# A change to a kernel

A Trainium2 kernel in Tile for eight cores. Each change is traced through the code before it is run; then its result is given, and at the end why.

## The reference

~~~python
import numpy as np
import jax
import jax.numpy as jnp
def _softmax(x, axis=-1):
    return jax.nn.softmax(x, axis=axis)
def _gelu(x):
    return jax.nn.gelu(x, approximate=True)
def _silu(x):
    return jax.nn.silu(x)
def _sigmoid(x):
    return jax.nn.sigmoid(x)
def _layernorm(x, axis=-1, eps=1e-05):
    m = jnp.mean(x, axis=axis, keepdims=True)
    v = jnp.var(x, axis=axis, keepdims=True)
    return (x - m) / jnp.sqrt(v + eps)
def _scatter_add(tgt, idx, src, axis=0):
    return tgt.at[idx].add(src)
def _segment_sum(src, seg, n):
    return jax.ops.segment_sum(src, seg, n)
kernel_name = 'mk_seq_preln_d1_jaxref_r4_6f2c23'
def setup_float32(seed: int=0):
    np.random.seed(seed)
    _w = jnp.asarray
    def _L0_attn_setup():
        import jax, jax.numpy as jnp
        import numpy as np
        B, T, D = (2, 512, 256)
        H = 16
        DH = D // H
        EPS = 1e-06
        def _feature_map(x):
            return jax.nn.elu(x) + 1.0
        key = jax.random.key(0)
        ks = jax.random.split(key, 9)
        s = 0.02
        return {'x': jax.random.normal(ks[0], (B, T, D), dtype=jnp.float32), 'Wq': jax.random.normal(ks[1], (D, D), dtype=jnp.float32) * s, 'bq': jnp.zeros((D,), dtype=jnp.float32), 'Wk': jax.random.normal(ks[2], (D, D), dtype=jnp.float32) * s, 'bk': jnp.zeros((D,), dtype=jnp.float32), 'Wv': jax.random.normal(ks[3], (D, D), dtype=jnp.float32) * s, 'bv': jnp.zeros((D,), dtype=jnp.float32), 'Wo': jax.random.normal(ks[4], (D, D), dtype=jnp.float32) * s, 'bo': jnp.zeros((D,), dtype=jnp.float32)}
    _L0_attn_in = _L0_attn_setup()
    def _L0_ffn_setup():
        import jax, jax.numpy as jnp
        import numpy as np
        D_MODEL = 256
        HIDDEN = 256
        NUM_EXPERTS = 8
        TOP_K = 2
        key = jax.random.key(0)
        ks = jax.random.split(key, 10)
        s = 0.02
        return {'x': jax.random.normal(ks[0], (2, 512, D_MODEL), dtype=jnp.float32), 'gate_w': jax.random.normal(ks[1], (NUM_EXPERTS, D_MODEL), dtype=jnp.float32) * s, 'up_w': jax.random.normal(ks[2], (NUM_EXPERTS, D_MODEL, HIDDEN), dtype=jnp.float32) * s, 'up_b': jnp.zeros((NUM_EXPERTS, HIDDEN), dtype=jnp.float32), 'down_w': jax.random.normal(ks[3], (NUM_EXPERTS, HIDDEN, D_MODEL), dtype=jnp.float32) * s, 'down_b': jnp.zeros((NUM_EXPERTS, D_MODEL), dtype=jnp.float32), 'sh_up_w': jax.random.normal(ks[4], (D_MODEL, HIDDEN), dtype=jnp.float32) * s, 'sh_up_b': jnp.zeros((HIDDEN,), dtype=jnp.float32), 'sh_down_w': jax.random.normal(ks[5], (HIDDEN, D_MODEL), dtype=jnp.float32) * s, 'sh_down_b': jnp.zeros((D_MODEL,), dtype=jnp.float32)}
    _L0_ffn_in = _L0_ffn_setup()
    _d = {'L0_attn_x': _L0_attn_in['x'], 'L0_attn_Wq': _L0_attn_in['Wq'], 'L0_attn_bq': _L0_attn_in['bq'], 'L0_attn_Wk': _L0_attn_in['Wk'], 'L0_attn_bk': _L0_attn_in['bk'], 'L0_attn_Wv': _L0_attn_in['Wv'], 'L0_attn_bv': _L0_attn_in['bv'], 'L0_attn_Wo': _L0_attn_in['Wo'], 'L0_attn_bo': _L0_attn_in['bo'], 'L0_ffn_gate_w': _L0_ffn_in['gate_w'], 'L0_ffn_up_w': _L0_ffn_in['up_w'], 'L0_ffn_up_b': _L0_ffn_in['up_b'], 'L0_ffn_down_w': _L0_ffn_in['down_w'], 'L0_ffn_down_b': _L0_ffn_in['down_b'], 'L0_ffn_sh_up_w': _L0_ffn_in['sh_up_w'], 'L0_ffn_sh_up_b': _L0_ffn_in['sh_up_b'], 'L0_ffn_sh_down_w': _L0_ffn_in['sh_down_w'], 'L0_ffn_sh_down_b': _L0_ffn_in['sh_down_b']}
    _x0 = _d['L0_attn_x']
    _d['L0_attn_x'] = jax.random.normal(jax.random.fold_in(jax.random.key(0), 1), (2, 2048, 256), dtype=_x0.dtype)
    del _x0
    return _d
def reference_float32(L0_attn_x, L0_attn_Wq, L0_attn_bq, L0_attn_Wk, L0_attn_bk, L0_attn_Wv, L0_attn_bv, L0_attn_Wo, L0_attn_bo, L0_ffn_gate_w, L0_ffn_up_w, L0_ffn_up_b, L0_ffn_down_w, L0_ffn_down_b, L0_ffn_sh_up_w, L0_ffn_sh_up_b, L0_ffn_sh_down_w, L0_ffn_sh_down_b):
    def _L0_attn_ref(x, Wq, bq, Wk, bk, Wv, bv, Wo, bo):
        import jax, jax.numpy as jnp
        import numpy as np
        B, T, D = (2, 512, 256)
        H = 16
        DH = D // H
        EPS = 1e-06
        def _feature_map(x):
            return jax.nn.elu(x) + 1.0
        b, t, d = x.shape
        q = (x @ Wq.T + bq).reshape(b, t, H, DH).transpose(0, 2, 1, 3)
        k = (x @ Wk.T + bk).reshape(b, t, H, DH).transpose(0, 2, 1, 3)
        v = (x @ Wv.T + bv).reshape(b, t, H, DH).transpose(0, 2, 1, 3)
        q = _feature_map(q)
        k = _feature_map(k)
        kv = jnp.einsum('bhtd,bhte->bhtde', k, v)
        kv_cum = jnp.cumsum(kv, axis=2)
        numerator = jnp.einsum('bhtd,bhtde->bhte', q, kv_cum)
        k_cum = jnp.cumsum(k, axis=2)
        denominator = jnp.einsum('bhtd,bhtd->bht', q, k_cum)
        denominator = jnp.maximum(denominator, EPS)[..., None]
        out = numerator / denominator
        out = out.transpose(0, 2, 1, 3).reshape(b, t, d)
        return out @ Wo.T + bo
    def _L0_ffn_ref(x, gate_w, up_w, up_b, down_w, down_b, sh_up_w, sh_up_b, sh_down_w, sh_down_b):
        import jax, jax.numpy as jnp
        import numpy as np
        D_MODEL = 256
        HIDDEN = 256
        NUM_EXPERTS = 8
        TOP_K = 2
        b, s, d = x.shape
        xf = x.reshape(-1, d)
        shared = jax.nn.silu(x @ sh_up_w + sh_up_b) @ sh_down_w + sh_down_b
        logits = xf @ gate_w.T
        scores = jax.nn.softmax(logits, axis=-1)
        topk_w, topk_i = jax.lax.top_k(scores, TOP_K)
        topk_w = topk_w / (topk_w.sum(axis=-1, keepdims=True) + 1e-20)
        comb = (jax.nn.one_hot(topk_i, NUM_EXPERTS, dtype=xf.dtype) * topk_w[..., None]).sum(axis=1)
        h = jnp.einsum('nd,edh->neh', xf, up_w) + up_b
        h = jax.nn.silu(h)
        ye = jnp.einsum('neh,ehd->ned', h, down_w) + down_b
        y = jnp.einsum('ned,ne->nd', ye, comb).reshape(b, s, d)
        return y + shared
    x = L0_attn_x
    x = x + _L0_attn_ref(_layernorm(x, axis=-1), L0_attn_Wq, L0_attn_bq, L0_attn_Wk, L0_attn_bk, L0_attn_Wv, L0_attn_bv, L0_attn_Wo, L0_attn_bo)
    x = x + _L0_ffn_ref(_layernorm(x, axis=-1), L0_ffn_gate_w, L0_ffn_up_w, L0_ffn_up_b, L0_ffn_down_w, L0_ffn_down_b, L0_ffn_sh_up_w, L0_ffn_sh_up_b, L0_ffn_sh_down_w, L0_ffn_sh_down_b)
    return x
_drawn_inputs = setup_float32
def setup_float32(seed=0):
    import zlib
    import numpy as np
    out = dict(_drawn_inputs(seed))
    spreads = {'L0_attn_bq': (0.0, 2.0),
     'L0_attn_bk': (0.0, 2.0),
     'L0_attn_bv': (0.0, 0.1),
     'L0_attn_bo': (0.0, 0.1),
     'L0_ffn_up_b': (0.0, 0.683),
     'L0_ffn_down_b': (0.0, 0.1),
     'L0_ffn_sh_up_b': (0.0, 0.475),
     'L0_ffn_sh_down_b': (0.0, 0.1)}
    factors = {'L0_attn_Wq': 22.239, 'L0_attn_Wk': 8.0, 'L0_attn_Wv': 7.22}
    for name, (base, spread) in spreads.items():
        noise = np.random.default_rng([zlib.crc32(name.encode()), seed]).standard_normal(out[name].shape)
        drawn = base * np.exp(spread * noise) if base else spread * noise
        out[name] = jnp.asarray(drawn.astype(out[name].dtype))
    for name, factor in factors.items():
        out[name] = (out[name] * factor).astype(out[name].dtype)
    return out
def setup_inputs():
    return {k: jnp.asarray(v).astype(jnp.bfloat16) for k, v in setup_float32(0).items()}
def reference(**inputs):
    out = reference_float32(**{k: v.astype(jnp.float32) for k, v in inputs.items()})
    return jax.tree.map(lambda v: v.astype(jnp.bfloat16), out)
~~~

## The kernel

This version passes the check below. Lines that stand in the diff are not repeated here, as marked.

~~~python
import concourse.bass as bass
from concourse import mybir
from concourse.libnrt import PhysicalAddress, get_dma_mask_from_physical, logical_to_physical_core_id
AF = mybir.ActivationFunctionType
OP = mybir.AluOpType
AX = mybir.AxisListType
F32 = mybir.dt.float32
BF16 = mybir.dt.bfloat16
P = 128
NT = 4
GROUP = [list(range(8))]
def input_shard_spec():
    return {"L0_attn_x": ("core_a", ("core_b", "hbm"), None)}
def kernel(tc, ins, outs):
    nc = tc.nc
    x = ins["L0_attn_x"]
    out = outs[0]
    with (
        tc.sbuf_pool(name="const", bufs=1) as cp,
        tc.sbuf_pool(name="work", bufs=2) as wp,
        tc.psum_pool(name="psum", bufs=1) as pp,
    ):
        def psum(shape, dtype, tag, bufs, name=None):
            return pp.tile(shape, dtype, tag=tag, bufs=bufs, name=name or tag)
        x_sb = cp.tile([P, NT, 256], BF16, name="x_sb")
        xv = x[:, :, :].rearrange("b (t p) d -> p (b t) d", p=P)
        w_sb = {nm: cp.tile([P, 2, 256], BF16, name="ld_" + nm) for nm in ("Wk", "Wv", "Wq", "Wo")}
        def load_w(eng, nm):
            eng.dma_start(out=w_sb[nm][:], in_=ins["L0_attn_" + nm][:, :].rearrange("(o p) d -> p o d", p=P))
# ... lines 30 to 44 stand in the diff
        gate_sb = cp.tile([8, 256], BF16, name="gate_sb")
        nc.sync.dma_start(out=gate_sb[:], in_=ins["L0_ffn_gate_w"][:, :])
        up_sb = cp.tile([P, 9, 2, 256], BF16, name="up_sb")
# ... lines 48 to 55 stand in the diff
            nc.sync.dma_start(out=up_sb[:, 2 * g:2 * g + 2],
                              in_=ins["L0_ffn_up_w"][2 * g:2 * g + 2].rearrange("e (k p) h -> p e k h", p=P))
            nc.sync.dma_start(out=dn_sb[:, 2 * g:2 * g + 2],
                              in_=ins["L0_ffn_down_w"][2 * g:2 * g + 2].rearrange("e (k p) h -> p e k h", p=P))
        ident = cp.tile([P, P], BF16, name="ident")
        nc.gpsimd.memset(ident[:], 0.0)
        nc.gpsimd.affine_select(out=ident[:], in_=ident[:], compare_op=OP.not_equal, fill=1.0,
# ... lines 63 to 69 stand in the diff
            for i, t in enumerate(tiles):
# ... lines 71 to 78 stand in the diff
                nc.vector.tensor_scalar(out=dst[:, t, :], in0=src[:, t, :], scalar1=mv[:, i, 0:1],
# ... lines 80 to 87 stand in the diff
                                base=0, pattern=[[0, 2], [-16, 8], [0, 17]], channel_multiplier=1)
        nc.gpsimd.affine_select(out=bd[:], in_=bd[:], compare_op=OP.is_ge, fill=0.0,
                                base=15, pattern=[[0, 2], [16, 8], [0, 17]], channel_multiplier=-1)
        va = cp.tile([P, NT, 16, 17], BF16, name="va")
        nc.gpsimd.memset(va[:, :, :, 16:17], 1.0)
        cmask = cp.tile([P, 4, P], BF16, name="cmask")
        nc.gpsimd.memset(cmask[:], 1.0)
        nc.gpsimd.affine_select(out=cmask[:], in_=cmask[:], compare_op=OP.is_ge, fill=0.0,
                                base=0, pattern=[[0, 4], [1, P]], channel_multiplier=-1)
        wtab = cp.tile([P, 8, 8], F32, name="wtab")
        nc.gpsimd.memset(wtab[:], 0.0)
        for me in range(8):
            b0 = 4 * (me // 4)
            if me > b0:
                nc.gpsimd.memset(wtab[:, me, b0:me], 1.0)
        pid = nc.gpsimd.partition_id()
        wsel = cp.tile([P, 8], F32, name="wsel")
        nc.gpsimd.tensor_copy(wsel[:].unsqueeze(1), wtab[:, bass.ds(pid, 1), :])
# ... lines 106 to 120 stand in the diff
            for o in range(2):
                for i in range(2):
                    nc.tensor.transpose(ps[:, i, o * P:(o + 1) * P], w_sb[nm][:, o, i * P:(i + 1) * P], ident[:])
            evac(out=wT[nm][:], in_=ps[:])
        def x_transpose(src, dst, hb, tag, bufs, evac):
            ps = psum([P, 2, 256], BF16, tag, bufs)
            for i in range(2):
                for d in range(2):
                    nc.tensor.transpose(ps[:, d, i * P:(i + 1) * P], src[:, 2 * hb + i, d * P:(d + 1) * P], ident[:])
            evac(out=dst[:, :, hb * 256:(hb + 1) * 256], in_=ps[:])
        w_transpose("Wk", "sc", 2, nc.scalar.copy)
        w_transpose("Wv", "sc", 2, nc.scalar.copy)
        ln_apply(x_sb, [0, 1], xn, *lnA)
        x_transpose(xn, xT, 0, "tr", 1, nc.scalar.copy)
        ln_apply(x_sb, [2, 3], xn, *lnB)
        x_transpose(xn, xT, 1, "mm", 2, nc.vector.tensor_copy)
        biasT = cp.tile([P, 22], F32, name="biasT")
        ps = psum([P, 22], BF16, "tr", 1)
        nc.tensor.transpose(ps[:], brow[:], ident[0:22, 0:22])
# ... lines 140 to 147 stand in the diff
            zs = []
            for m in range(2):
                ps = psum([P, 512], F32, "mm", 2)
                zs.append(ps)
# ... lines 152 to 174 stand in the diff
            for i in range(2):
                for m in range(2):
# ... lines 177 to 183 stand in the diff
                nc.tensor.matmul(st[:, m], lhsT=ktok[:, t, m, :], rhs=va[:, t, m * 8:(m + 1) * 8, :],
                                 start=(t == 0 and m == 0), stop=(t == NT - 1), skip_group_check=True)
            if t < NT - 1:
                nc.vector.tensor_tensor(out=S[:, t + 1], in0=st[:], in1=bd[:], op=OP.mult)
        tot = cp.tile([P, 2, 8, 17], F32, name="tot")
        nc.vector.tensor_tensor(out=tot[:], in0=st[:], in1=bd[:], op=OP.mult)
        red = cp.tile([P, 2, 17], F32, name="red")
        nc.vector.tensor_reduce(out=red[:], in_=tot[:].rearrange("p m h e -> p m e h"), axis=AX.X, op=OP.add)
        every = cp.tile([P, 8, 34], F32, name="every")
        with tc.collective(replica_groups=GROUP, shared_outs=[every[:]], sems=1) as cc:
            (recv,) = cc.sems
            inc = cc.remote_dma_broadcast_einops(every[:], red[:].rearrange("p m e -> p (m e)"),
                                                 remote_sem=recv, repeat="R p f -> S p R f")
            cc.wait_inc(recv, inc, acquire=[every[:]])
        eo = cp.tile([P, 2], F32, name="eo")
        nc.vector.tensor_reduce(out=eo[:, 0:1], in_=bd[:, 0, 0:8:2, 0], axis=AX.X, op=OP.add)
        nc.vector.tensor_reduce(out=eo[:, 1:2], in_=bd[:, 0, 1:8:2, 0], axis=AX.X, op=OP.add)
        qk("Wq", phq, 0)
# ... lines 202 to 208 stand in the diff
            for j in range(4):
                sc = psum([P, 2, 2, P], F32, "sc" if j % 2 else "mm", 2)
                for m in range(2):
                    nc.tensor.matmul(sc[:, m], lhsT=phk[32 * j:32 * j + 32, m, t * P:(t + 1) * P],
                                     rhs=qm[32 * j:32 * j + 32, m, t], start=True, stop=True)
                scv = sc[:].rearrange("p m o q -> p (m o) q")
                if j % 2 == 0:
                    nc.vector.tensor_tensor(out=pT[:, t, j], in0=scv, in1=cmask[:], op=OP.mult)
                else:
                    nc.scalar.copy(out=pT[:, t, j], in_=scv)
                    nc.gpsimd.affine_select(out=pT[:, t, j], in_=pT[:, t, j], compare_op=OP.is_ge, fill=0.0,
                                            base=0, pattern=[[0, 4], [1, P]], channel_multiplier=-1)
        Sx = cp.tile([P, 2, 8, 17], BF16, name="Sx")
        def prefix():
            pre = cp.tile([P, 34, 8], F32, name="pre")
            nc.vector.tensor_tensor(out=pre[:], in0=every[:].rearrange("p r f -> p f r"),
                                    in1=wsel[:].unsqueeze(1).broadcast_to([P, 34, 8]), op=OP.mult)
# ... lines 226 to 237 stand in the diff
            if t > 0:
                for m in range(2):
                    nc.tensor.matmul(acc[:, m * 8:(m + 1) * 8, :], lhsT=phq[:, m, t * P:(t + 1) * P], rhs=S[:, t, m],
                                     start=first, stop=False, skip_group_check=True)
                    first = False
            for j in range(4):
                for m in range(2):
                    for o in range(2):
                        h = m * 8 + 2 * j + o
                        nc.tensor.matmul(acc[:, h, :], lhsT=pT[:, t, j, m * 2 + o, :], rhs=va[:, t, h, :],
                                         start=first, stop=False, skip_group_check=True)
                        first = False
            for m in range(2):
                nc.tensor.matmul(acc[:, m * 8:(m + 1) * 8, :], lhsT=phq[:, m, t * P:(t + 1) * P], rhs=Sx[:, m],
                                 start=False, stop=True, skip_group_check=True)
            den = wp.tile([P, 16], F32, name="den")
            nc.vector.tensor_scalar(out=den[:], in0=acc[:, :, 16], scalar1=1e-6, scalar2=None, op0=OP.max)
            nc.vector.reciprocal(out=den[:], in_=den[:])
            at = wp.tile([P, 16, 16], BF16, name="at")
            nc.vector.tensor_tensor(out=at[:], in0=acc[:, :, 0:16],
                                    in1=den[:].unsqueeze(2).broadcast_to([P, 16, 16]), op=OP.mult)
            return at
        def wo(t, at):
            atf = at[:].rearrange("p h e -> p (h e)")
            ps = psum([P, 2, P], BF16, "tr", 1)
            for d in range(2):
                nc.tensor.transpose(ps[:, d, :], atf[:, d * P:(d + 1) * P], ident[:])
            aT = wp.tile([P, 2, P], BF16, name="aT")
            nc.scalar.copy(out=aT[:], in_=ps[:])
            po = psum([P, 256], F32, "acc", 2)
            for ki in range(2):
                nc.tensor.matmul(po[:], lhsT=aT[:, ki, :], rhs=wT["Wo"][:, ki, :], start=(ki == 0), stop=(ki == 1))
            nc.vector.tensor_tensor(out=x1[:, t], in0=po[:], in1=xb[:, t], op=OP.add)
        def chain(hb):
            tiles = [2 * hb, 2 * hb + 1]
            ats = []
            for t in tiles:
                ats.append(attn(t))
                yield "attn"
# ... lines 277 to 283 stand in the diff
            yield "x2T"
            lg = psum([P, 2, 8], F32, "tr", 1)
            for i, t in enumerate(tiles):
                for ki in range(2):
                    nc.tensor.matmul(lg[:, i], lhsT=x2T[:, ki, t * P:(t + 1) * P], rhs=gT[:, ki, :],
                                     start=(ki == 0), stop=(ki == 1))
            mx = wp.tile([P, 2, 8], F32, name="mx")
            ix = wp.tile([P, 2, 8], mybir.dt.uint32, name="ix")
            ixf = wp.tile([P, 2, 2], F32, name="ixf")
            th = wp.tile([P, 2, 8], F32, name="th")
            ex = wp.tile([P, 2, 8], F32, name="ex")
            ssum = wp.tile([P, 2], F32, name="ssum")
            w12 = wp.tile([P, 2, 2], F32, name="w12")
            c2 = wp.tile([P, 2, 8], F32, name="c2")
            for i in range(2):
                nc.vector.max(out=mx[:, i], in_=lg[:, i])
            nc.vector.tensor_tensor(out=th[:], in0=mx[:], in1=mx[:, :, 0:1].broadcast_to([P, 2, 8]), op=OP.subtract)
            nc.scalar.activation(out=th[:], in_=th[:], func=AF.Tanh, scale=0.5)
            for i in range(2):
                nc.vector.max_index(out=ix[:, i], in_max=mx[:, i], in_values=lg[:, i])
            nc.vector.tensor_copy(ixf[:], ix[:, :, 0:2])
            nc.vector.tensor_scalar(out=ex[:], in0=th[:], scalar1=-1.0, scalar2=1.0, op0=OP.mult, op1=OP.add)
            nc.vector.reciprocal(out=ex[:], in_=ex[:])
            nc.vector.scalar_tensor_tensor(out=ex[:], in0=th[:], scalar=1.0, in1=ex[:], op0=OP.add, op1=OP.mult)
            nc.vector.tensor_reduce(out=ssum[:], in_=ex[:], axis=AX.X, op=OP.add)
            nc.vector.scalar_tensor_tensor(out=ssum[:], in0=ssum[:], scalar=1e-20, in1=ex[:, :, 1], op0=OP.mult, op1=OP.add)
            nc.vector.tensor_tensor(out=ssum[:], in0=ssum[:], in1=ex[:, :, 0], op=OP.add)
            nc.vector.reciprocal(out=ssum[:], in_=ssum[:])
            nc.vector.tensor_tensor(out=w12[:], in0=ex[:, :, 0:2], in1=ssum[:].unsqueeze(2).broadcast_to([P, 2, 2]), op=OP.mult)
            for i, t in enumerate(tiles):
                nc.vector.tensor_scalar(out=c2[:, i], in0=iota8[:], scalar1=ixf[:, i, 0:1], scalar2=w12[:, i, 0:1],
                                        op0=OP.is_equal, op1=OP.mult)
                nc.vector.tensor_scalar(out=ex[:, i], in0=iota8[:], scalar1=ixf[:, i, 1:2], scalar2=w12[:, i, 1:2],
# ... lines 317 to 391 stand in the diff
        ps = psum([P, 2, 8], BF16, "tr", 1)
        for i in range(2):
# ... lines 394 to 422 stand in the diff
                r = arm.logical % 8
                p0 = logical_to_physical_core_id((arm.logical - r) % 128, arm.node_id_4, trn_type="TRN2")
                if r == 0:
                    tot_inc = 0
                    for q in range(1, 8):
                        pq = logical_to_physical_core_id((arm.logical - r) % 128 + q, arm.node_id_4, trn_type="TRN2")
                        tot_inc += bin(get_dma_mask_from_physical(pq, arm.pa.phys)).count("1")
                    cc.wait_entry_barrier(synchronizes=[gath])
                    cc.wait_inc(recv, tot_inc, acquire=[gath])
                else:
# ... lines 433 to 448 stand in the diff
~~~

## The check

Each version is built for the chip and then run in the instruction-level simulator with its race detector on. The run must end, and the outputs must be finite and agree with the reference within bounds. A version can fail by a data race, a semaphore race, a deadlock, NaN or inf, wrong values, a read of memory that it has not written, or a refusal by the build. The simulator fills memory that was never written with NaN and refuses most reads of bytes that still belong to an earlier tile. Tile gives a tile its slot at its first write; tiles of one tag take their slots in the order in which the code first writes them, while other ready work may be reordered; a deadlock over slots is found when the kernel is built.

## Change 1, to the kernel above

~~~diff
--- before.py
+++ after.py
@@ -30,15 +30,15 @@
         nc.sync.dma_start(out=x_sb[:, 0:2, :], in_=xv[:, 0:2, :])
         nc.scalar.dma_start(out=x_sb[:, 2:4, :], in_=xv[:, 2:4, :])
         load_w(nc.sync, "Wk")
-        load_w(nc.scalar, "Wv")
+        load_w(nc.sync, "Wv")
         load_w(nc.sync, "Wq")
         brow = cp.tile([22, P], BF16, name="brow")
         nc.sync.dma_start(out=brow[2:4, :], in_=ins["L0_attn_bk"][:].rearrange("(a p) -> a p", p=P))
         nc.sync.dma_start(out=brow[0:2, :], in_=ins["L0_attn_bq"][:].rearrange("(a p) -> a p", p=P))
         nc.sync.dma_start(out=brow[4:20, :], in_=ins["L0_ffn_up_b"][:, :].rearrange("e (a p) -> (e a) p", p=P))
         nc.sync.dma_start(out=brow[20:22, :], in_=ins["L0_ffn_sh_up_b"][:].rearrange("(a p) -> a p", p=P))
-        bv_bc = cp.tile([P, 256], BF16, name="bv_bc")
-        nc.sync.dma_start(out=bv_bc[:], in_=ins["L0_attn_bv"][:].unsqueeze(0).broadcast_to([P, 256]))
+        bv_row = cp.tile([1, 256], BF16, name="bv_row")
+        nc.sync.dma_start(out=bv_row[:], in_=ins["L0_attn_bv"][:].unsqueeze(0))
         load_w(nc.sync, "Wo")
         bo_bc = cp.tile([P, 256], BF16, name="bo_bc")
         nc.sync.dma_start(out=bo_bc[:], in_=ins["L0_attn_bo"][:].unsqueeze(0).broadcast_to([P, 256]))
@@ -48,8 +48,7 @@
         dn_sb = cp.tile([P, 9, 2, 256], BF16, name="dn_sb")
         nc.sync.dma_start(out=up_sb[:, 8], in_=ins["L0_ffn_sh_up_w"][:, :].rearrange("(k p) h -> p k h", p=P))
         nc.sync.dma_start(out=dn_sb[:, 8], in_=ins["L0_ffn_sh_down_w"][:, :].rearrange("(k p) h -> p k h", p=P))
-        brhs = cp.tile([P, 256], BF16, name="brhs")
-        nc.vector.memset(brhs[:], 0.0)
+        brhs = cp.tile([9, 256], BF16, name="brhs")
         nc.sync.dma_start(out=brhs[0:8, :], in_=ins["L0_ffn_down_b"][:, :])
         nc.sync.dma_start(out=brhs[8:9, :], in_=ins["L0_ffn_sh_down_b"][:].unsqueeze(0))
         for g in range(4):
@@ -63,7 +62,13 @@
                                 base=0, pattern=[[-1, P]], channel_multiplier=1)
         mhalf = cp.tile([P, 2], F32, name="mhalf")
         nc.gpsimd.memset(mhalf[:], -0.5)
-        def ln_stats(src, tiles, key):
+        eps_t = cp.tile([P, 1], F32, name="eps_t")
+        nc.vector.memset(eps_t[:], 1e-5)
+        ones1 = cp.tile([1, P], BF16, name="ones1")
+        nc.vector.memset(ones1[:], 1.0)
+        nc.scalar.preload_act_table_set("natural_log_exp_and_others")
+        last_exp = [None]
+        def ln_stats(src, tiles, key, on_act):
             n = len(tiles)
             st6 = wp.tile([P, n, 6], F32, name="st6" + key)
             mv = wp.tile([P, n, 2], F32, name="mv" + key)
@@ -71,8 +76,12 @@
                 nc.vector.bn_stats(out=st6[:, i, :], in_=src[:, t, :])
                 nc.vector.bn_aggr(out=mv[:, i, :], in_=st6[:, i, :])
             rstd = wp.tile([P, n], F32, name="rs" + key)
-            nc.gpsimd.tensor_scalar(out=rstd[:], in0=mv[:, :, 1], scalar1=1e-5, scalar2=None, op0=OP.add)
-            nc.gpsimd.tensor_tensor(out=rstd[:], in0=rstd[:], in1=mhalf[:, 0:n], op=OP.pow)
+            if on_act:
+                nc.scalar.activation(out=rstd[:], in_=mv[:, :, 1], func=AF.Ln, bias=eps_t[:])
+                last_exp[0] = nc.scalar.activation(out=rstd[:], in_=rstd[:], func=AF.Exp, scale=-0.5)
+            else:
+                nc.gpsimd.tensor_scalar(out=rstd[:], in0=mv[:, :, 1], scalar1=1e-5, scalar2=None, op0=OP.add)
+                nc.gpsimd.tensor_tensor(out=rstd[:], in0=rstd[:], in1=mhalf[:, 0:n], op=OP.pow)
             return mv, rstd
         def ln_apply(src, tiles, dst, mv, rstd):
             for i, t in enumerate(tiles):
@@ -80,8 +89,8 @@
                                         scalar2=rstd[:, i:i + 1], op0=OP.subtract, op1=OP.mult)
         xn = cp.tile([P, NT, 256], BF16, name="xn")
         xT = cp.tile([P, 2, 512], BF16, name="xT")
-        lnA = ln_stats(x_sb, [0, 1], "a")
-        lnB = ln_stats(x_sb, [2, 3], "a")
+        lnA = ln_stats(x_sb, [0, 1], "a", True)
+        lnB = ln_stats(x_sb, [2, 3], "a", True)
         bd = cp.tile([P, 2, 8, 17], BF16, name="bd")
         nc.gpsimd.memset(bd[:], 1.0)
         nc.gpsimd.affine_select(out=bd[:], in_=bd[:], compare_op=OP.is_ge, fill=0.0,
@@ -106,15 +115,10 @@
         iota8 = cp.tile([P, 8], F32, name="iota8")
         nc.gpsimd.iota(out=iota8[:], pattern=[[1, 8]], base=0, channel_multiplier=0,
                        allow_small_or_imprecise_dtypes=True)
-        comb = cp.tile([P, NT, P], BF16, name="comb")
+        comb = cp.tile([P, NT, 16], F32, name="comb")
         nc.gpsimd.memset(comb[:], 0.0)
         nc.gpsimd.memset(comb[:, :, 8:9], 1.0)
-        xb = cp.tile([P, NT, 256], F32, name="xb")
-        for t in range(NT):
-            nc.gpsimd.tensor_tensor(out=xb[:, t], in0=x_sb[:, t], in1=bo_bc[:], op=OP.add)
-        gathA = cp.tile([P, 8, 2, 256], BF16, name="gathA")
-        gathB = cp.tile([P, 8, 2, 256], BF16, name="gathB")
-        nc.gpsimd.memset(gathA[:].bitcast(F32), 0.0)
+        combb = cp.tile([P, NT, 16], BF16, name="combb")
         wT = {nm: cp.tile([P, 2, 256], BF16, name="T_" + nm) for nm in ("Wk", "Wv", "Wq", "Wo")}
         def w_transpose(nm, tag, bufs, evac):
             ps = psum([P, 2, 256], BF16, tag, bufs)
@@ -140,8 +144,6 @@
         nc.vector.tensor_copy(biasT[:], ps[:])
         bias1 = cp.tile([P, 4], F32, name="bias1")
         nc.vector.tensor_scalar(out=bias1[:], in0=biasT[:, 0:4], scalar1=1.0, scalar2=None, op0=OP.add)
-        nbias = cp.tile([P, 4], F32, name="nbias")
-        nc.vector.tensor_scalar(out=nbias[:], in0=biasT[:, 0:4], scalar1=-1.0, scalar2=None, op0=OP.mult)
         phk = cp.tile([P, 2, 512], BF16, name="phk")
         phq = cp.tile([P, 2, 512], BF16, name="phq")
         def qk(nm, dst, col):
@@ -152,23 +154,20 @@
                 for ki in range(2):
                     nc.tensor.matmul(ps[:], lhsT=wT[nm][:, ki, m * P:(m + 1) * P], rhs=xT[:, ki, :],
                                      start=(ki == 0), stop=(ki == 1))
-            es = [wp.tile([P, 512], F32, name="eexp%d" % m) for m in range(2)]
-            nc.scalar.activation(out=es[0][:], in_=zs[0][:], func=AF.Relu, bias=nbias[:, col:col + 1], scale=-1.0)
-            nc.vector.tensor_scalar(out=es[1][:], in0=zs[1][:], scalar1=biasT[:, col + 1:col + 2], scalar2=0.0,
-                                    op0=OP.add, op1=OP.min)
-            nc.scalar.activation(out=es[0][:], in_=es[0][:], func=AF.Exp, scale=-1.0)
-            nc.scalar.activation(out=es[1][:], in_=es[1][:], func=AF.Exp)
-            for m in range(2):
+            for m in range(2):
+                e = wp.tile([P, 512], F32, name="eexp", bufs=4)
+                nc.scalar.activation(out=e[:], in_=zs[m][:], func=AF.Exp, bias=biasT[:, col + m:col + m + 1])
+                nc.gpsimd.tensor_scalar(out=e[:], in0=e[:], scalar1=1.0, scalar2=None, op0=OP.min)
                 nc.vector.scalar_tensor_tensor(out=dst[:, m, :], in0=zs[m][:], scalar=bias1[:, col + m:col + m + 1],
-                                               in1=es[m][:], op0=OP.add, op1=OP.max)
+                                               in1=e[:], op0=OP.add, op1=OP.max)
         qk("Wk", phk, 2)
         for t in range(NT):
             ps = psum([P, 256], F32, "sc", 2)
             for ki in range(2):
                 nc.tensor.matmul(ps[:], lhsT=xT[:, ki, t * P:(t + 1) * P], rhs=wT["Wv"][:, ki, :],
-                                 start=(ki == 0), stop=(ki == 1))
-            nc.vector.tensor_tensor(out=va[:, t, :, 0:16], in0=ps[:].rearrange("p (h e) -> p h e", e=16),
-                                    in1=bv_bc[:].rearrange("p (h e) -> p h e", e=16), op=OP.add)
+                                 start=(ki == 0), stop=False)
+            nc.tensor.matmul(ps[:], lhsT=ones1[:], rhs=bv_row[:], start=False, stop=True)
+            nc.scalar.copy(out=va[:, t, :, 0:16], in_=ps[:].rearrange("p (h e) -> p h e", e=16))
         ktok = cp.tile([P, NT, 2, P], BF16, name="ktok")
         for u in range(2):
             ps = psum([P, 2, 2, P], BF16, "acc", 2)
@@ -177,7 +176,7 @@
                     nc.tensor.transpose(ps[:, i, m, :], phk[:, m, (2 * u + i) * P:(2 * u + i + 1) * P], ident[:])
             (nc.scalar.copy if u == 0 else nc.vector.tensor_copy)(out=ktok[:, 2 * u:2 * u + 2], in_=ps[:])
         w_transpose("Wq", "tr", 1, nc.scalar.copy)
-        st = psum([P, 2, 8, 17], F32, "dacc", 1)
+        st = psum([P, 2, 8, 17], F32, "st", 1)
         S = cp.tile([P, NT, 2, 8, 17], BF16, name="S")
         for t in range(NT):
             for m in range(2):
@@ -202,7 +201,7 @@
         qm = cp.tile([P, 2, NT, 2, P], BF16, name="qm")
         for m in range(2):
             for o in range(2):
-                nc.vector.tensor_scalar(out=qm[:, m, :, o, :], in0=phq[:, m, :].rearrange("p (t q) -> p t q", q=P),
+                nc.gpsimd.tensor_scalar(out=qm[:, m, :, o, :], in0=phq[:, m, :].rearrange("p (t q) -> p t q", q=P),
                                         scalar1=eo[:, o:o + 1], scalar2=None, op0=OP.mult)
         pT = cp.tile([P, NT, 4, 4, P], BF16, name="pT")
         def scores(t):
@@ -226,12 +225,12 @@
             spf = cp.tile([P, 2, 17], F32, name="spf")
             nc.vector.tensor_reduce(out=spf[:].rearrange("p m e -> p (m e)"), in_=pre[:], axis=AX.X, op=OP.add)
             nc.vector.tensor_tensor(out=Sx[:], in0=bd[:], in1=spf[:].unsqueeze(2).broadcast_to([P, 2, 8, 17]), op=OP.mult)
+        xb = cp.tile([P, NT, 256], F32, name="xb")
         x1 = cp.tile([P, NT, 256], F32, name="x1")
         x2n = cp.tile([P, NT, 256], BF16, name="x2n")
         x2T = cp.tile([P, 2, 512], BF16, name="x2T")
         gT = cp.tile([P, 2, 8], BF16, name="gT")
-        combT = cp.tile([P, 512], BF16, name="combT")
-        bc = cp.tile([P, 8, 512], BF16, name="bc")
+        combT = cp.tile([16, 512], BF16, name="combT")
         def attn(t):
             acc = psum([P, 16, 17], F32, "acc", 2)
             first = True
@@ -277,7 +276,10 @@
             for t, at in zip(tiles, ats):
                 wo(t, at)
             yield "wo"
-            ln = ln_stats(x1, tiles, "b")
+            ln = ln_stats(x1, tiles, "b", hb == 0)
+            if hb == 0:
+                with tc.issue_after(last_exp[0].ins):
+                    nc.scalar.preload_act_table_set("silu_and_others")
             ln_apply(x1, tiles, x2n, *ln)
             yield "ln"
             x_transpose(x2n, x2T, hb, "tr", 1, nc.scalar.copy)
@@ -317,75 +319,47 @@
                                         op0=OP.is_equal, op1=OP.mult)
             nc.vector.tensor_tensor(out=comb[:, 2 * hb:2 * hb + 2, 0:8], in0=c2[:], in1=ex[:], op=OP.add)
             yield "router"
-            for g in range(4):
-                pb = psum([P, 2, 2, P], F32, "acc", 2)
-                for q in range(2):
-                    for i, t in enumerate(tiles):
-                        e = 2 * g + q
-                        nc.tensor.matmul(pb[:, q, i], lhsT=comb[:, t, e:e + 1].broadcast_to([P, P]), rhs=ident[:],
-                                         start=True, stop=True)
-                nc.scalar.copy(out=bc[:, 2 * g:2 * g + 2, hb * 256:(hb + 1) * 256],
-                               in_=pb[:].rearrange("p q i t -> p q (i t)"))
-            ps = psum([P, 256], BF16, "tr", 1)
-            for i, t in enumerate(tiles):
-                nc.tensor.transpose(ps[:, i * P:(i + 1) * P], comb[:, t, :], ident[:])
+            nc.gpsimd.tensor_copy(combb[:, 2 * hb:2 * hb + 2, :], comb[:, 2 * hb:2 * hb + 2, :])
+            ps = psum([16, 256], BF16, "tr", 1)
+            for i, t in enumerate(tiles):
+                nc.tensor.transpose(ps[:, i * P:(i + 1) * P], combb[:, t, :], ident[:])
             nc.vector.tensor_copy(combT[:, hb * 256:(hb + 1) * 256], ps[:])
             yield "bc"
         y = cp.tile([P, NT, 256], BF16, name="y")
-        def moe(hb):
-            tiles = [2 * hb, 2 * hb + 1]
-            order = (8, 0, 1, 2, 3, 4, 5, 6, 7)
-            hcs = {}
-            def up(e):
-                ps = psum([P, 2, 256], F32, "mm" if order.index(e) % 2 else "sc", 2)
+        yacc = cp.tile([P, NT, 256], F32, name="yacc")
+        ORDER = (8, 0, 1, 2, 3, 4, 5, 6, 7)
+        def up(hb, e):
+            n = ORDER.index(e)
+            ps = psum([P, 2, 256], F32, ("mm", "mm", "st")[n % 3], (2, 2, 1)[n % 3])
+            for m in range(2):
+                for ki in range(2):
+                    nc.tensor.matmul(ps[:, m], lhsT=up_sb[:, e, ki, m * P:(m + 1) * P],
+                                     rhs=x2T[:, ki, hb * 256:(hb + 1) * 256], start=(ki == 0), stop=(ki == 1))
+            hh = wp.tile([P, 2, 256], BF16, name="hh", bufs=9)
+            col = 20 if e == 8 else 4 + 2 * e
+            for m in range(2):
+                nc.scalar.activation(out=hh[:, m], in_=ps[:, m], func=AF.Silu, bias=biasT[:, col + m:col + m + 1])
+            return hh
+        def down(hb, e, hh, tiles):
+            ps = psum([P, 2, 256], F32, "sc", 2)
+            for t in tiles:
+                i = t - 2 * hb
                 for m in range(2):
-                    for ki in range(2):
-                        nc.tensor.matmul(ps[:, m], lhsT=up_sb[:, e, ki, m * P:(m + 1) * P],
-                                         rhs=x2T[:, ki, hb * 256:(hb + 1) * 256], start=(ki == 0), stop=(ki == 1))
-                hh = wp.tile([P, 2, 256], BF16, name="hh", bufs=8)
-                col = 20 if e == 8 else 4 + 2 * e
-                for m in range(2):
-                    nc.scalar.activation(out=hh[:, m], in_=ps[:, m], func=AF.Silu, bias=biasT[:, col + m:col + m + 1])
-                hcs[e] = hh
-            def scale(e):
-                if e < 8:
-                    hc = wp.tile([P, 2, 256], BF16, name="hc", bufs=4)
-                    nc.vector.tensor_tensor(
-                        out=hc[:], in0=hcs[e][:],
-                        in1=bc[:, e, hb * 256:(hb + 1) * 256].unsqueeze(1).broadcast_to([P, 2, 256]), op=OP.mult)
-                    hcs[e] = hc
-            up(8)
-            yield "up8"
-            up(0)
-            yield "up0"
-            up(1)
-            yield "up1"
-            up(2)
-            yield "up2"
-            dacc = psum([P, 2, 256], F32, "dacc", 1)
-            def down(e):
-                for i, t in enumerate(tiles):
-                    for m in range(2):
-                        nc.tensor.matmul(dacc[:, i], lhsT=hcs[e][:, m, i * P:(i + 1) * P], rhs=dn_sb[:, e, m, :],
-                                         start=(e == 8 and i == 0 and m == 0), stop=False, skip_group_check=True)
-            down(8)
-            yield "down8"
-            for n in range(8):
-                scale(n)
-                if n + 3 < 8:
-                    up(n + 3)
-                down(n)
-                yield "down%d" % n
-            for i, t in enumerate(tiles):
-                nc.tensor.matmul(dacc[:, i], lhsT=combT[:, t * P:(t + 1) * P], rhs=brhs[:], start=False, stop=True,
-                                 skip_group_check=True)
-            nc.vector.tensor_tensor(out=y[:, tiles[0]:tiles[1] + 1], in0=dacc[:], in1=x1[:, tiles[0]:tiles[1] + 1], op=OP.add)
-            yield "y"
-        def until(g, what):
-            for s in g:
-                if s == what:
-                    return
-        cA, cB, mA, mB = chain(0), chain(1), moe(0), moe(1)
+                    nc.tensor.matmul(ps[:, i], lhsT=hh[:, m, i * P:(i + 1) * P], rhs=dn_sb[:, e, m, :],
+                                     start=(m == 0), stop=(m == 1))
+            a, b = tiles[0], tiles[-1] + 1
+            if e == 8:
+                nc.vector.tensor_tensor(out=yacc[:, a:b], in0=ps[:, a - 2 * hb:b - 2 * hb], in1=x1[:, a:b], op=OP.add)
+            else:
+                for t in tiles:
+                    nc.vector.scalar_tensor_tensor(out=(y if e == 7 else yacc)[:, t], in0=ps[:, t - 2 * hb],
+                                                   scalar=comb[:, t, e:e + 1], in1=yacc[:, t], op0=OP.mult, op1=OP.add)
+        def down_bias(hb, tiles):
+            ps = psum([P, 2, 256], F32, "sc", 2)
+            for i, t in enumerate(tiles):
+                nc.tensor.matmul(ps[:, i], lhsT=combT[0:9, t * P:(t + 1) * P], rhs=brhs[:], start=True, stop=True)
+            a, b = tiles[0], tiles[-1] + 1
+            nc.vector.tensor_tensor(out=yacc[:, a:b], in0=ps[:], in1=yacc[:, a:b], op=OP.add)
         scores(0)
         scores(1)
         w_transpose("Wo", "tr", 1, nc.scalar.copy)
@@ -394,29 +368,24 @@
             nc.tensor.transpose(ps[:, i, :], gate_sb[:, i * P:(i + 1) * P], ident[0:8, 0:8])
         nc.vector.tensor_copy(gT[:], ps[:])
         prefix()
-        next(cA)
-        next(cA)
+        for t in range(NT):
+            nc.gpsimd.tensor_tensor(out=xb[:, t], in0=x_sb[:, t], in1=bo_bc[:], op=OP.add)
+        for _ in chain(0):
+            pass
         scores(2)
-        until(cA, "wo")
         scores(3)
-        nc.gpsimd.memset(gathB[:].bitcast(F32), 0.0)
-        until(cA, "x2T")
-        next(cB)
-        until(cA, "router")
-        until(mA, "up0")
-        next(cB)
-        until(cA, "bc")
-        until(mA, "up1")
-        until(cB, "wo")
-        until(mA, "down0")
-        until(cB, "ln")
-        until(mA, "down2")
-        until(cB, "x2T")
-        until(mA, "down4")
-        until(cB, "router")
-        until(mA, "down6")
-        until(cB, "bc")
-        until(mA, "down7")
+        for _ in chain(1):
+            pass
+        gathA = cp.tile([P, 8, 2, 256], BF16, name="gathA")
+        gathB = cp.tile([P, 2, 8, 256], BF16, name="gathB")
+        for h in range(4):
+            nc.gpsimd.memset(gathA[:, 2 * h:2 * h + 2].bitcast(F32), 0.0)
+        for h in range(4):
+            nc.gpsimd.memset(gathB[:, h // 2, 4 * (h % 2):4 * (h % 2) + 4].bitcast(F32), 0.0)
+        for e in ORDER:
+            down(0, e, up(0, e), [0, 1])
+            if e == 1:
+                down_bias(0, [0, 1])
         ov = out[:, :, :].rearrange("b (r t p) d -> p (b r) t d", p=P, t=NT)
         def piece(cc, recv, gath, dsts, srcs):
             for arm in tc.SwitchCoreId([mybir.EngineType.Pool], n=512):
@@ -433,16 +402,22 @@
                     dst = PhysicalAddress.from_phys(p0)
                     mask = get_dma_mask_from_physical(arm.pa.phys, p0)
                     cc.remote_dma(dsts(r), srcs, remote_sem=recv, pid=dst.pnc, routing_id=dst.rid, dma_engine_mask=mask)
-        until(mB, "up0")
-        until(mA, "y")
-        with tc.collective(replica_groups=GROUP, shared_outs=[gathA[:], gathB[:]], sems=2) as cc:
-            until(mB, "down3")
+        gB = [gathB[:, 0], gathB[:, 1]]
+        with tc.collective(replica_groups=GROUP, shared_outs=[gathA[:], gB[0], gB[1]], sems=3) as cc:
+            hs = {}
+            for e in ORDER[:6]:
+                down(1, e, up(1, e), [2, 3])
+                if e == 1:
+                    down_bias(1, [2, 3])
             piece(cc, cc.sems[0], gathA[:], lambda r: gathA[:, r], y[:, 0:2])
             nc.sync.dma_start(out=ov[:, 0, 0:2], in_=y[:, 0:2])
             for t in range(2):
                 nc.sync.dma_start(out=ov[:, 1:8, t], in_=gathA[:, 1:8, t])
-            until(mB, "y")
-            piece(cc, cc.sems[1], gathB[:], lambda r: gathB[:, r], y[:, 2:4])
-        nc.sync.dma_start(out=ov[:, 0, 2:4], in_=y[:, 2:4])
-        for t in range(2):
-            (nc.sync if t else nc.scalar).dma_start(out=ov[:, 1:8, 2 + t], in_=gathB[:, 1:8, t])
+            for e in ORDER[6:]:
+                hs[e] = up(1, e)
+            for t in (2, 3):
+                for e in ORDER[6:]:
+                    down(1, e, hs[e], [t])
+                nc.sync.dma_start(out=ov[:, 0, t], in_=y[:, t])
+                piece(cc, cc.sems[t - 1], gB[t - 2], lambda r: gathB[:, t - 2, r], y[:, t])
+                nc.sync.dma_start(out=ov[:, 1:8, t], in_=gathB[:, t - 2, 1:8])
~~~

### Trace

1. The diff in order.
 - `load_w(nc.sync, "Wv")`: queue changed.
 - `bv_row` [1,256] replaces `bv_bc`; `brhs` shrinks to [9,256] and loses its memset.
 - New `eps_t`, `ones1`, an activation table preload, and an Ln/Exp branch in `ln_stats`.
 - `comb` becomes F32 [P,NT,16], with a bf16 `combb`; `xb`, `gathA`, `gathB` move later.
 - `nbias` goes; `qk` uses Exp, a Pool min and the DVE max.
 - The V bias becomes a K=1 matmul; PSUM tag "dacc" becomes "st"; `qm` moves to Pool.
 - `combT` is [16,512]; `bc` is removed.
 - The MoE becomes `up`/`down`/`down_bias` with an SBUF accumulator `yacc`.
 - The chains run straight through; the collective has three pieces on three semaphores, and `gathB` is [P,2,8,256].

2. `bv_row`: is the new operand legal and written? The sync DMA fills [1,256]; `ones1` is memset over [1,P]. `matmul(ps[:], lhsT=ones1[:], rhs=bv_row[:], start=False, stop=True)` contracts over one partition and gives [128,256], every row being bv. It follows ki=0 (start=True) and ki=1 into the same 256 columns, so `has_written` is set and it adds. `scalar.copy` then writes `va[:, t, :, 0:16]`; column 16 keeps its Pool memset of 1.0.

3. `brhs` without a memset: are any rows unwritten? Rows 0..7 come from down_b and row 8 from sh_down_b, nine of nine. Its only reader is `rhs=brhs[:]`, with `lhsT=combT[0:9, ...]`, so K=9 on both sides. Nothing unwritten is streamed.

4. `ln_stats` with `on_act`: Ln(var + eps), then Exp(-0.5·), gives rstd. `eps_t` is written by the vector memset before the first read. With key "a", `lnA` and `lnB` are both live, and the pool has bufs=2. With hb=1 the Pool branch still reads `mhalf`, whose memset remains.

5. Can the tables be wrong? `last_exp[0]` at hb == 0 is the Exp of key "b". The issue_after block puts the silu preload behind that Exp on the same engine. The Wq Exps lie upstream of it: phq feeds `attn`, `wo`, x1, then stats, so none can follow the preload through lack of an edge. Tanh is used after the preload. The Trainium skill states that a pass of the compiler back end puts a load before each activation that needs one (ScalarE: Activation LUTs). Whether the name "silu_and_others" is accepted is not in the printed lines.

6. `qk`: is the feature map still right? e = min(exp(z+b),1) and out = max(z+b+1, e). For z+b=2 this is max(3,1)=3; for -1, max(0,0.368)=0.368. Does the unclamped Exp overflow? The Wq scale is 0.02·22.239=0.445, times 16 about 7.1; with bias spread 2 the deviation is about 7.4. An extreme near five deviations is 37, and e^37 is about 1e16, far below the fp32 limit reached near 88. Pool touches only the SBUF `e`; PSUM `zs` is read by ACT and DVE. "eexp" has four slots for two calls of two tiles. No printed reader of `nbias` remains.

7. PSUM banks: sc 2, mm 2, tr 1, acc 2, st 1, which is 8. `st` holds 2·8·17·4 = 1088 bytes and `up` holds 2048, so one bank each.
 - Tag order for hb=0: n=0 mm, n=1 mm, n=2 st, ..., n=8 st. The first "st" reuse follows the readers of the running sum, `tot` and `S`, none of which depends on the MoE.
 - "sc" is written by `scores`, then by `down`. Each tile is drained by work that needs no later "sc" tile.
 - Both `acc` tiles of `attn` are drained into `at` before `wo` asks for that tag; `at` has two slots for two live tiles. No slot cycle appears.

8. `qm` on Pool: in0 is phq, the scalar is `eo` [P,1] F32, the output is bf16, all SBUF. `eo` comes from DVE and Tile orders it across engines. Here each lane stays in its own partition.

9. `comb`: zeros, column 8 = 1.0, columns 0:8 from the router. `combb[:, 2hb:2hb+2, :]` is copied whole, so 16 defined columns. The transpose [128,16] to [16,128] is bf16 into bf16; two fill the [16,256] tile. `combT[0:9]` then carries eight weights and a one for the shared bias. `comb[:, t, e:e+1]` is F32, legal as a per-partition scalar.

10. `down`, first trip, hb=0, e=8: four matmuls, ps[:,0] with m=0 start and m=1 stop, then ps[:,1]. The second start clears the bank's bits, not its data, and group 0 is already complete. `yacc[:,0:2] = ps + x1`.
 - Middle, e=1: `yacc += comb·ps` per tile, then `down_bias` adds the [9]-contracted bias.
 - Last, e=7: it writes `y`. All nine experts and the bias enter once.
 - hb=1: ORDER[:6] is 8,0,1,2,3,4 with the bias after 1. ORDER[6:] is 5,6,7, `up` once each into `hs` with tags mm, mm, st.
 - t=2: i=0, writing and reading ps[:,0] only. t=3: i=1, ps[:,1] only. The unwritten half is never read. "hh" has nine slots, and three are held while both t loops read them.

11. `xb` moved: the four Pool adds are traced before `chain(0)`, whose `wo` reads `xb[:, t]`. `scores(2)` and `scores(3)` precede `chain(1)`, so pT[:,2..3] exist; `gT` and `Sx` precede both chains.

12. The gathers: are all bytes initialised? gathA slots 0-1, 2-3, 4-5, 6-7. gathB: h=0 → [0,0:4], 1 → [0,4:8], 2 → [1,0:4], 3 → [1,4:8]. These are traced before the collective, so non-root stores of slots 1..7 read zeros.

13. The semaphores: piece A uses sems[0], t=2 sems[1], t=3 sems[2], each with a single `wait_inc(recv, tot_inc, acquire=[gath])`. Each of seven senders sends one DMA per piece, and tot_inc sums the same seven masks, which do not depend on size. No two pieces share a semaphore, so an early t=3 arrival cannot satisfy t=2's wait. Shapes: `gathB[:, t-2, r]` and `y[:, t]` are both [P,256]. The lambda reads t during the call to `piece`, before t advances.

14. Does anything race with the incoming writes? The root issues `wait_entry_barrier(synchronizes=[gath])` for each view, and all three views are in `shared_outs`. The stores follow the acquire of the same view. The sender's `y[:,2]` is not rewritten while t=3 proceeds. The roots only receive and the senders only send, and the printed sender arm has no wait on a recv semaphore, so no ring of waits forms.

15. Space: `bc` (8 KiB) and `hc` leave, while `yacc` (4 KiB) and small tiles arrive. The growth is not positive, so no sum is needed.

16. Weighing: no certain fault was met. The riskiest new access is the split gathB written remotely in two pieces; it is closed by sems=3 with `cc.sems[t - 1]` and the per-view `acquire`. What remains uncertain is the builder's handling of the preload names and of two views of one tile in `shared_outs`. The forecast is a pass.

Verdict before the run: it passes the check (chance of passing: 82 in 100).

### Result

The version produced NaN or inf.

~~~text
concourse.bass_interp.WorkerFailure: Worker process crashed during simulation: 1 (exit code 1)
Worker 1 raised bass_rust.NonfiniteError: dt.float32@mm_318_set:[[512, 128], [1, 512]]_acted has 128 nonfinite elements, 0.1953125%
~~~

## Trying a fix

The message names a float32 `mm` tile, 128 by 512; `_acted` likely marks an activation's result. Only `qk` activates so wide an `mm` tile, through the unclamped `Exp` that the change put before the min. Step 6 treats x and `Wq` as independent. But `L0_attn_x` is drawn from `fold_in(key(0), 1)` and `Wq` from `ks[1]`; 128 bad elements fit these being one random stream, so that token t of batch 0 repeats row t of `Wq`. Then q[t, t] is about 0.02 · 22.239 · 256 = 114, past 88. With m=0 the diagonal has 128 elements: 128/65536 is the printed 0.1953125%. The check stops at the inf already produced, before the later min can remove it. The repair must clamp z+b at 0 before `Exp`. The vector engine can read `zs` in PSUM; Pool cannot. The other `Exp`, in `ln_stats`, is bounded by eps.

~~~diff
--- before.py
+++ after.py
@@ -157,6 +157,7 @@
             for m in range(2):
                 e = wp.tile([P, 512], F32, name="eexp", bufs=4)
-                nc.scalar.activation(out=e[:], in_=zs[m][:], func=AF.Exp, bias=biasT[:, col + m:col + m + 1])
-                nc.gpsimd.tensor_scalar(out=e[:], in0=e[:], scalar1=1.0, scalar2=None, op0=OP.min)
+                nc.vector.tensor_scalar(out=e[:], in0=zs[m][:], scalar1=biasT[:, col + m:col + m + 1], scalar2=0.0,
+                                        op0=OP.add, op1=OP.min)
+                nc.scalar.activation(out=e[:], in_=e[:], func=AF.Exp)
                 nc.vector.scalar_tensor_tensor(out=dst[:, m, :], in0=zs[m][:], scalar=bias1[:, col + m:col + m + 1],
                                                in1=e[:], op0=OP.add, op1=OP.max)
~~~

`Exp` now sees at most 0, so its result lies between 0 and 1, and max(z+b+1, e) is the same feature map. The add and min repeat a form the passing kernel used. Tiles, slots and bytes stay as they were; the in-place `Exp` is ordered by Tile. `last_exp` still names the `Exp` of `ln_stats`. What remains is a later fault that the stop hid, in the table preloads or the three-piece collective; neither looks likely. Chance of passing: 80 in 100.

The patched version passed the check.

The run confirms that a clamp before `Exp` removes the nonfinite values and that nothing later in the version fails the check; the shared random stream itself was not tested, and the patched version was not run on a chip. The patch removes the inf at which the check stopped; the feature map is the same in both forms, since a min against 1.0 after `Exp` gives the same value as a clamp at 0 before it. It gives up the `Exp` that reads PSUM with its bias and the min on Pool: the vector engine now adds and clamps both halves.

## Why change 1 failed

The rule comes from the message: a nonfinite activation result stops the run, even where a later instruction would remove it. In fp32, Exp must therefore see an argument below about 88.7.

Before the change both halves kept to this: one took Relu with `scale=-1.0` and then Exp with `scale=-1.0`, the other took `op1=OP.min` against 0.0 before Exp. Neither could exceed 1.

On a chip only the checker objects: the inf would meet `scalar1=1.0` under min, and the later max picks z+b+1. This was not run.

The trace in hindsight. Step 6 went wrong. It asked the right question and closed it with "An extreme near five deviations is 37, and e^37 is about 1e16", without comparing the keys in the printed setup.

The removed lines were a second sign: Relu with `scale=-1.0` on one half and `op1=OP.min` on the other bounded the argument before Exp. Step 6 checked that max(z+b+1, e) is algebraically right, but treated a clamp after Exp as equal to one before it apart from that estimate. Step 16 left this Exp out of its ranking. The patched version passed with this one place mended, so the run showed no second fault.

To carry over. When a clamp moves from before an Exp to after it, bound the Exp's argument from the actual input draw, including whether activations and weights share a random key, since this checker rejects an intermediate inf even if a later min removes it.
